# Output projection on the tensor engine split into two half-accumulations over neighbouring slots of the scan

A Trainium2 kernel in raw Bass, reviewed for correctness before it was run.

## The reference

~~~python
import numpy as np
import jax
import jax.numpy as jnp
def _softmax(x, axis=-1):
    return jax.nn.softmax(x, axis=axis)
def _gelu(x):
    return jax.nn.gelu(x, approximate=True)
def _silu(x):
    return jax.nn.silu(x)
def _sigmoid(x):
    return jax.nn.sigmoid(x)
def _layernorm(x, axis=-1, eps=1e-05):
    m = jnp.mean(x, axis=axis, keepdims=True)
    v = jnp.var(x, axis=axis, keepdims=True)
    return (x - m) / jnp.sqrt(v + eps)
def _scatter_add(tgt, idx, src, axis=0):
    return tgt.at[idx].add(src)
def _segment_sum(src, seg, n):
    return jax.ops.segment_sum(src, seg, n)
kernel_name = 'mk_seq_postln_d1_jaxref_r4_ffdbf2'
def setup_inputs(seed: int=0):
    np.random.seed(seed)
    _w = jnp.asarray
    def _L0_attn_setup():
        import jax, jax.numpy as jnp
        import numpy as np
        D_MODEL = 512
        EXPAND = 2
        D_STATE = 128
        D_CONV = 4
        HEADDIM = D_MODEL // 32
        D_INNER = EXPAND * D_MODEL
        NHEADS = D_INNER // HEADDIM
        CONV_DIM = D_INNER + 2 * D_STATE
        D_IN_PROJ = 2 * D_INNER + 2 * D_STATE + NHEADS
        CHUNK = 64
        BATCH, SEQLEN = (1, 1024)
        EPS = 1e-05
        def silu(x):
            return x * jax.nn.sigmoid(x)
        def _causal_decay(dA):
            cs = jnp.cumsum(dA, axis=-1)
            d = cs[..., :, None] - cs[..., None, :]
            c = dA.shape[-1]
            mask = jnp.tril(jnp.ones((c, c), bool))
            return jnp.where(mask, jnp.exp(jnp.where(mask, d, 0.0)), 0.0)
        def _chunked_scan(x, dt, A, B, C):
            b, l, h, p = x.shape
            n = B.shape[-1]
            nc = l // CHUNK
            xc = x.reshape(b, nc, CHUNK, h, p)
            dtc = dt.reshape(b, nc, CHUNK, h)
            Bc = B.reshape(b, nc, CHUNK, n)
            Cc = C.reshape(b, nc, CHUNK, n)
            dA = dtc * A
            dA_cum = jnp.cumsum(dA, axis=2)
            L = _causal_decay(jnp.moveaxis(dA, 2, 3))
            Xdt = xc * dtc[..., None]
            Y_diag = jnp.einsum('bzcn,bzsn,bzhcs,bzshp->bzchp', Cc, Bc, L, Xdt)
            decay_states = jnp.exp(dA_cum[:, :, -1:, :] - dA_cum)
            states = jnp.einsum('bzcn,bzch,bzchp->bzhpn', Bc, decay_states, Xdt)
            chunk_decay = jnp.exp(dA_cum[:, :, -1, :])
            def step(hprev, inp):
                st, dec = inp
                return (hprev * dec[:, :, None, None] + st, hprev)
            init = jnp.zeros((b, h, p, n), x.dtype)
            _, prev = jax.lax.scan(step, init, (jnp.moveaxis(states, 1, 0), jnp.moveaxis(chunk_decay, 1, 0)))
            prev = jnp.moveaxis(prev, 0, 1)
            Y_off = jnp.einsum('bzcn,bzhpn,bzch->bzchp', Cc, prev, jnp.exp(dA_cum))
            return (Y_diag + Y_off).reshape(b, l, h, p)
        key = jax.random.key(seed)
        ks = jax.random.split(key, 8)
        s = 0.02
        u = jax.random.normal(ks[0], (BATCH, SEQLEN, D_MODEL), jnp.float32)
        in_proj_w = jax.random.normal(ks[1], (D_IN_PROJ, D_MODEL), jnp.float32) * s
        conv_w = jax.random.normal(ks[2], (CONV_DIM, D_CONV), jnp.float32) * 0.2
        conv_b = jax.random.normal(ks[3], (CONV_DIM,), jnp.float32) * 0.02
        dt = jnp.exp(jax.random.uniform(ks[4], (NHEADS,)) * (np.log(0.1) - np.log(0.001)) + np.log(0.001))
        dt_bias = dt + jnp.log(-jnp.expm1(-dt))
        A_log = jnp.log(jax.random.uniform(ks[5], (NHEADS,), minval=1.0, maxval=16.0))
        D = jnp.ones((NHEADS,), jnp.float32)
        norm_weight = jnp.ones((D_INNER,), jnp.float32)
        out_proj_w = jax.random.normal(ks[6], (D_MODEL, D_INNER), jnp.float32) * s
        return dict(u=u, in_proj_w=in_proj_w, conv_w=conv_w, conv_b=conv_b, dt_bias=dt_bias, A_log=A_log, D=D, norm_weight=norm_weight, out_proj_w=out_proj_w)
    _L0_attn_in = _L0_attn_setup()
    def _L0_ffn_setup():
        import jax, jax.numpy as jnp
        import numpy as np
        _FP4_LUT = jnp.array([0.0, 0.5, 1.0, 1.5, 2.0, 3.0, 4.0, 6.0, -0.0, -0.5, -1.0, -1.5, -2.0, -3.0, -4.0, -6.0], dtype=jnp.float32)
        GROUP_SIZE = 128
        EPS = 1e-06
        def _dequant_fp4(packed_i32, scales_f16, group_size):
            out_f, in_p = packed_i32.shape
            w = packed_i32.astype(jnp.uint32)
            shifts = jnp.arange(8, dtype=jnp.uint32) * 4
            nib = w[:, :, None] >> shifts & jnp.uint32(15)
            vals = _FP4_LUT[nib.astype(jnp.int32)].reshape(out_f, in_p * 8)
            s = scales_f16.astype(jnp.float32).T
            s_full = jnp.repeat(s, group_size, axis=1)
            return vals * s_full
        key = jax.random.key(seed)
        k1, k2, k3, k4, k5 = jax.random.split(key, 5)
        B, S, H, I = (4, 512, 512, 1408)
        x = jax.random.normal(k1, (B, S, H), dtype=jnp.float32)
        gate_up_packed = jax.random.randint(k2, (2 * I, H // 8), 0, 2147483647, dtype=jnp.int32)
        gate_up_scales = jax.random.uniform(k3, (H // GROUP_SIZE, 2 * I), dtype=jnp.float32).astype(jnp.float16)
        down_packed = jax.random.randint(k4, (H, I // 8), 0, 2147483647, dtype=jnp.int32)
        down_scales = jax.random.uniform(k5, (I // GROUP_SIZE, H), dtype=jnp.float32).astype(jnp.float16)
        return {'x': x, 'gate_up_packed': gate_up_packed, 'gate_up_scales': gate_up_scales, 'down_packed': down_packed, 'down_scales': down_scales}
    _L0_ffn_in = _L0_ffn_setup()
    _d = {'L0_attn_u': _L0_attn_in['u'], 'L0_attn_in_proj_w': _L0_attn_in['in_proj_w'], 'L0_attn_conv_w': _L0_attn_in['conv_w'], 'L0_attn_conv_b': _L0_attn_in['conv_b'], 'L0_attn_dt_bias': _L0_attn_in['dt_bias'], 'L0_attn_A_log': _L0_attn_in['A_log'], 'L0_attn_D': _L0_attn_in['D'], 'L0_attn_norm_weight': _L0_attn_in['norm_weight'], 'L0_attn_out_proj_w': _L0_attn_in['out_proj_w'], 'L0_ffn_gate_up_packed': _L0_ffn_in['gate_up_packed'], 'L0_ffn_gate_up_scales': _L0_ffn_in['gate_up_scales'], 'L0_ffn_down_packed': _L0_ffn_in['down_packed'], 'L0_ffn_down_scales': _L0_ffn_in['down_scales']}
    _x0 = _d['L0_attn_u']
    _d['L0_attn_u'] = jax.random.normal(jax.random.fold_in(jax.random.key(seed), 1), (8, 512, 512), dtype=_x0.dtype)
    del _x0
    return _d
def reference(L0_attn_u, L0_attn_in_proj_w, L0_attn_conv_w, L0_attn_conv_b, L0_attn_dt_bias, L0_attn_A_log, L0_attn_D, L0_attn_norm_weight, L0_attn_out_proj_w, L0_ffn_gate_up_packed, L0_ffn_gate_up_scales, L0_ffn_down_packed, L0_ffn_down_scales):
    def _L0_attn_ref(u, in_proj_w, conv_w, conv_b, dt_bias, A_log, D, norm_weight, out_proj_w):
        import jax, jax.numpy as jnp
        import numpy as np
        D_MODEL = 512
        EXPAND = 2
        D_STATE = 128
        D_CONV = 4
        HEADDIM = D_MODEL // 32
        D_INNER = EXPAND * D_MODEL
        NHEADS = D_INNER // HEADDIM
        CONV_DIM = D_INNER + 2 * D_STATE
        D_IN_PROJ = 2 * D_INNER + 2 * D_STATE + NHEADS
        CHUNK = 64
        BATCH, SEQLEN = (1, 1024)
        EPS = 1e-05
        def silu(x):
            return x * jax.nn.sigmoid(x)
        def _causal_decay(dA):
            cs = jnp.cumsum(dA, axis=-1)
            d = cs[..., :, None] - cs[..., None, :]
            c = dA.shape[-1]
            mask = jnp.tril(jnp.ones((c, c), bool))
            return jnp.where(mask, jnp.exp(jnp.where(mask, d, 0.0)), 0.0)
        def _chunked_scan(x, dt, A, B, C):
            b, l, h, p = x.shape
            n = B.shape[-1]
            nc = l // CHUNK
            xc = x.reshape(b, nc, CHUNK, h, p)
            dtc = dt.reshape(b, nc, CHUNK, h)
            Bc = B.reshape(b, nc, CHUNK, n)
            Cc = C.reshape(b, nc, CHUNK, n)
            dA = dtc * A
            dA_cum = jnp.cumsum(dA, axis=2)
            L = _causal_decay(jnp.moveaxis(dA, 2, 3))
            Xdt = xc * dtc[..., None]
            Y_diag = jnp.einsum('bzcn,bzsn,bzhcs,bzshp->bzchp', Cc, Bc, L, Xdt)
            decay_states = jnp.exp(dA_cum[:, :, -1:, :] - dA_cum)
            states = jnp.einsum('bzcn,bzch,bzchp->bzhpn', Bc, decay_states, Xdt)
            chunk_decay = jnp.exp(dA_cum[:, :, -1, :])
            def step(hprev, inp):
                st, dec = inp
                return (hprev * dec[:, :, None, None] + st, hprev)
            init = jnp.zeros((b, h, p, n), x.dtype)
            _, prev = jax.lax.scan(step, init, (jnp.moveaxis(states, 1, 0), jnp.moveaxis(chunk_decay, 1, 0)))
            prev = jnp.moveaxis(prev, 0, 1)
            Y_off = jnp.einsum('bzcn,bzhpn,bzch->bzchp', Cc, prev, jnp.exp(dA_cum))
            return (Y_diag + Y_off).reshape(b, l, h, p)
        b, l, _ = u.shape
        zxbcdt = u @ in_proj_w.T
        z, xBC, dt_raw = jnp.split(zxbcdt, [D_INNER, D_INNER + CONV_DIM], axis=-1)
        xt = jnp.transpose(xBC, (0, 2, 1))
        conv = jax.lax.conv_general_dilated(xt, conv_w[:, None, :], (1,), [(D_CONV - 1, 0)], dimension_numbers=('NCH', 'OIH', 'NCH'), feature_group_count=CONV_DIM)
        xBC = silu(jnp.transpose(conv + conv_b[None, :, None], (0, 2, 1)))
        x, B, C = jnp.split(xBC, [D_INNER, D_INNER + D_STATE], axis=-1)
        dt = jax.nn.softplus(dt_raw + dt_bias)
        A = -jnp.exp(A_log)
        xh = x.reshape(b, l, NHEADS, HEADDIM)
        y = _chunked_scan(xh, dt, A, B, C)
        y = y + xh * D[:, None]
        y = y.reshape(b, l, D_INNER)
        yg = y * silu(z)
        yn = yg * jax.lax.rsqrt(jnp.mean(yg * yg, axis=-1, keepdims=True) + EPS) * norm_weight
        return yn @ out_proj_w.T
    def _L0_ffn_ref(x, gate_up_packed, gate_up_scales, down_packed, down_scales):
        import jax, jax.numpy as jnp
        import numpy as np
        _FP4_LUT = jnp.array([0.0, 0.5, 1.0, 1.5, 2.0, 3.0, 4.0, 6.0, -0.0, -0.5, -1.0, -1.5, -2.0, -3.0, -4.0, -6.0], dtype=jnp.float32)
        GROUP_SIZE = 128
        EPS = 1e-06
        def _dequant_fp4(packed_i32, scales_f16, group_size):
            out_f, in_p = packed_i32.shape
            w = packed_i32.astype(jnp.uint32)
            shifts = jnp.arange(8, dtype=jnp.uint32) * 4
            nib = w[:, :, None] >> shifts & jnp.uint32(15)
            vals = _FP4_LUT[nib.astype(jnp.int32)].reshape(out_f, in_p * 8)
            s = scales_f16.astype(jnp.float32).T
            s_full = jnp.repeat(s, group_size, axis=1)
            return vals * s_full
        I = gate_up_packed.shape[0] // 2
        w_gu = _dequant_fp4(gate_up_packed, gate_up_scales, GROUP_SIZE)
        w_down = _dequant_fp4(down_packed, down_scales, GROUP_SIZE)
        gate_up = jnp.einsum('bsh,oh->bso', x, w_gu)
        gate, up = (gate_up[..., :I], gate_up[..., I:])
        h = jax.nn.silu(gate) * up
        y = jnp.einsum('bsi,hi->bsh', h, w_down)
        rms = jnp.sqrt(jnp.mean(y * y, axis=-1, keepdims=True) + EPS)
        return y / rms
    x = L0_attn_u
    x = _layernorm(x + _L0_attn_ref(x, L0_attn_in_proj_w, L0_attn_conv_w, L0_attn_conv_b, L0_attn_dt_bias, L0_attn_A_log, L0_attn_D, L0_attn_norm_weight, L0_attn_out_proj_w), axis=-1)
    x = _layernorm(x + _L0_ffn_ref(x, L0_ffn_gate_up_packed, L0_ffn_gate_up_scales, L0_ffn_down_packed, L0_ffn_down_scales), axis=-1)
    return x
_drawn_inputs = setup_inputs
def setup_inputs(seed=0):
    import zlib
    import numpy as np
    out = dict(_drawn_inputs(seed))
    spreads = {'L0_attn_D': (1.0, 0.2), 'L0_attn_norm_weight': (1.0, 0.2)}
    factors = {}
    for name, (base, spread) in spreads.items():
        noise = np.random.default_rng([zlib.crc32(name.encode()), seed]).standard_normal(out[name].shape)
        drawn = base * np.exp(spread * noise) if base else spread * noise
        out[name] = jnp.asarray(drawn.astype(out[name].dtype))
    for name, factor in factors.items():
        out[name] = (out[name] * factor).astype(out[name].dtype)
    return out
~~~

## The kernel before

This version passed the check below.

Parts that the change does not touch are left out, as marked.

~~~python
from contextlib import ExitStack
import numpy as np
import concourse.bass as bass
from concourse import mybir
ALU = mybir.AluOpType
ACT = mybir.ActivationFunctionType
AX = mybir.AxisListType
F32 = mybir.dt.float32
F16 = mybir.dt.float16
BF16 = mybir.dt.bfloat16
I32 = mybir.dt.int32
U16 = mybir.dt.uint16
RMAX = bass.bass_isa.ReduceOp.max
P = 128
NB = 8
L = 512
DM = 512
KT = DM // P
DI = 1024
CT = DI // P
NH = 64
HD = DI // NH
NS = 128
NP = NH // 2
CH = 64
NC = L // CH
NG = 4
LH = L // 2
SLOTS = NC * NG
TT = L // P
TAPS = 4
IN_COLS = NH + 2 * NS + 2 * DI
FI = 1408
FT = FI // P
GU_SCALES = KT * 2 * FI // P
GU_ORDER = [("g", 0), ("g", 2), ("u", 0), ("u", 2), ("g", 1), ("g", 3), ("u", 1), ("u", 3)]
UE = len(GU_ORDER)
UNITS = FT * UE
TILE_UNITS = UNITS // TT
ALL_SCALES = GU_SCALES + FT * DM // P
MAXES_READY, W_SCALED = 2, 6
XB_COLS = NH + 2 * NS + DI
W_BLOCKS = [(0, NH + 2 * NS)] + [(NH + 2 * NS + i * 4 * P, 4 * P) for i in range(2 * DI // (4 * P))]
W_NEEDED = {"dt": 1, "x0": 2, "x4": 3, "z0": 4, "z4": 5}
DT_STEPS = 25
DT_PART = [1, 3, 7, 12, 16]
DT_SLOT = {9: 0, 11: 1, 13: 2, 17: 3, 19: 4}
SPLIT_SLOT = {k + 1: (k,) for k in range(KT)}
DEC = 352
NEG = -1.0e30
LOG1P = [2.0 / (2 * k + 1) for k in range(8)]
HEAD = ["a0", "z1", "z2", "e0", "a1", "e1", "z3", "a2", "e2", "z4", "z5", "z6", "z7"]
TAIL = {"pro": ["x7", "z0"] + HEAD, "body": ["x7", "z0", "o3", "q3"] + HEAD, "last": ["o3", "q3"]}
AUX_ORDER = (0, 2, 1)
NA = len(AUX_ORDER)
PRO_USES = [(0, "dt"), (0, "B"), (0, "C")] + [(0, f"x{i}") for i in range(CT - 1)]
BODY_USES = [(5, "dt"), (7, "B"), (9, "C"), (11, "x0"), (12, "q0"), (14, "o0"), (15, "x1"), (17, "x2"),
             (19, "x3"), (20, "q1"), (22, "o1"), (23, "x4"), (25, "x5"), (27, "x6"), (28, "q2"), (30, "o2")]
LAST_USES = [(12, "q0"), (14, "o0"), (20, "q1"), (22, "o1"), (28, "q2"), (30, "o2")]
CONV_TILES = ["B", "C"] + [f"x{i}" for i in range(CT)]
IN_COL = {"dt": 0, "B": NH, "C": NH + NS}
IN_COL |= {f"x{i}": NH + 2 * NS + i * P for i in range(CT)}
IN_COL |= {f"z{i}": NH + 2 * NS + DI + i * P for i in range(CT)}
def need(eng, sem, value):
    if isinstance(value, int) and value <= 0:
        return
    eng.wait_ge(sem, value)
def banks_of(uses):
    return [i % 2 for i in range(len(uses))]
class Stage:
    def __init__(self, kind, b):
        self.kind = kind
        self.scan = b if kind != "pro" else None
        self.proj = {"pro": 0, "body": b + 1, "last": None}[kind]
        uses = {"pro": PRO_USES, "body": BODY_USES, "last": LAST_USES}
        uses = {k: u + [(SLOTS, name) for name in TAIL[k] if name[0] not in "ae" and name != "q3"] for k, u in uses.items()}
        self.uses, self.tail = uses[kind], TAIL[kind]
        pro, body = [[banks_of(uses[k]).count(i) for i in range(2)] for k in ("pro", "body")]
        self.base = [0, 0] if kind == "pro" else [b * body[i] + pro[i] for i in range(2)]
    def bank(self, name):
        at = [u for _, u in self.uses].index(name)
        banks = banks_of(self.uses)
        count = self.base[banks[at]] + banks[:at].count(banks[at])
        return banks[at], count, count + 1
    def at(self, slot):
        return [u for s, u in self.uses if s == slot]
    def before(self):
        return Stage("pro", 0) if isinstance(self.scan, int) and self.scan == 0 else Stage("body", self.scan - 1)
    def last_z(self):
        found = [self.bank(f"z{i}") for i in (CT - 2, CT - 1)]
        assert found[0][0] != found[1][0]
        return [(bk, full) for bk, _, full in found]
class Period:
    def __init__(self, f, par, at):
        self.f, self.d, self.par = f, f - 1, par
        self.gate, self.down, self.older, self.next = at < NB, 1 <= at <= NB, at >= 2, at + 1 < NB
        self.first = at == 0
    def tiles(self, u, lag):
        at = u - lag
        if self.older and at == 0:
# ... lines 101 to 108 left out
    def hidden(self, m):
        if m == 0:
            return (1 - self.par, FT - 1) if self.down else None
        return (self.par, m - 1) if self.gate else None
def periods(eng, run):
    for at in range(2):
# ... lines 115 to 131 left out
def build(nc, u_t, u_tok, w_in_t, conv_w, conv_b, dt_bias, a_log, d_skip, norm_w, w_out_t,
# ... lines 133 to 135 left out
    with ctx:
        def sem(name):
            return ctx.enter_context(nc.semaphore(name))
        cs_dram = nc.dram_tensor("cs_dram", [nb, 3 * NH, L], BF16, kind="Internal")
        ld_dram = nc.dram_tensor("ld_dram", [nb, 3, CT, NG, 2, L], BF16, kind="Internal")
        e_dram = nc.dram_tensor("e_dram", [nb, NH, L], F32, kind="Internal")
        end_dram = nc.dram_tensor("end_dram", [nb, NH, NC], F32, kind="Internal")
        x1_dram = nc.dram_tensor("x1_dram", [nb * L, DM], F32, kind="Internal")
        gu_dram = nc.dram_tensor("gu_dram", [KT, P, 2 * FI], F16, kind="Internal")
        dn_dram = nc.dram_tensor("dn_dram", [2, P, FT, DM], F16, kind="Internal")
        def keep(name, shape, dt=F32):
            return ctx.enter_context(nc.sbuf_tensor(name, shape, dt))
# ... lines 148 to 158 left out
        def sb(name, shape, dt=F32):
            return p1.enter_context(nc.sbuf_tensor(name, shape, dt))
# ... lines 161 to 230 left out
        def w_src(k, col, n):
            return w_xb[k][:, col:col + n] if col < XB_COLS else w_z[k][:, col - XB_COLS:col - XB_COLS + n]
        p2 = ExitStack()
        def sb2(name, shape, dt=F32):
            return p2.enter_context(nc.sbuf_tensor(name, shape, dt))
# ... lines 236 to 266 left out
        def bank(name):
            return ctx.enter_context(nc.psum_tensor(name, [P, 512], F32))
# ... lines 269 to 301 left out
        u_lo_done = sem("u_lo_done")
        in_full = [sem("in_full0"), sem("in_full1")]
        q3_full = sem("q3_full")
        q3_free = sem("q3_free")
        in_free = [sem("in_free0"), sem("in_free1")]
        tap3 = sem("tap3")
        conv_chain = sem("conv_chain")
# ... lines 309 to 325 left out
        y_done = sem("y_done")
        gate_done = sem("gate_done")
        sq_done = sem("sq_done")
        sum_chain = sem("sum_chain")
# ... lines 330 to 357 left out
        W_STEPS = KT + 2
        N_GW = 16 * (W_STEPS + 3)
        FW_DMA, FW_STEPS = 16 * 4, 4 * KT + 6 * 2
        def fw_dmas(k):
            return 16 * (k // 2 + 1) + 16 * (k >= KT)
        TURN_AT = [12 + TILE_UNITS * i for i in range(KT)]
        TILE_MMS = 3 * FT
        assert UNITS % TT == 0 and 2 * TILE_MMS == 3 * TILE_UNITS
        N_SMALL, N_CONST = 16 * 5, 16 * 17
        PARTS_OUT = 16 * 18
        E_OUT, EBC_IN = 16 * 8, 16 * 8
        SLICE_G, SLICE_D = 2 * FI // NB, DM // NB
        assert SLICE_G == DEC and FT * SLICE_D == 2 * DEC
        fw_units = [("g", i) for i in range(KT)] + [("d", i) for i in range(2)]
        DECODE_AT = {"body": {21: [(0, 0), (0, 1)], 25: [(0, 2), (0, 3)], 27: [(1, 0), (1, 1)], 29: [(1, 2), (1, 3)]},
                     "last": {n: [(n // 4, n % 4)] for n in range(24)}}
        DECODE_LATE = {"body": [2, 3, 4, 5], "last": []}
# ... lines 375 to 380 left out
        def _(sp):
# ... lines 382 to 423 left out
            def load_ebc(b, pair):
                sp.wait_ge(e_out, (b + 1) * E_OUT)
                settled(sp)
                need(sp, y1_done, b * 7 + (2 * pair - 3 if pair >= 2 else 0))
                settled(sp)
                t = slice(pair * 2 * CH, (pair + 1) * 2 * CH)
# ... lines 430 to 450 left out
            def load_fw(b, k):
# ... lines 452 to 455 left out
                if kind == "g":
                    loads = [(words, gu_words[i * P:(i + 1) * P, bass.ds(b * SLICE_G, DEC)])]
                else:
                    cols = bass.ds(b * SLICE_D + i * (SLICE_D // 2), SLICE_D // 2)
                    loads = [(dst.rearrange("p (g n) -> p g n", g=FT), src[:, :, cols])
# ... lines 461 to 484 left out
            def room_free(last):
                for bk, full in last.before().last_z():
                    sp.wait_ge(in_full[bk], full)
                sp.wait_ge(silu_done, nb * 3)
                sp.wait_ge(u_max, nb + 1)
                sp.wait_ge(parts_out, nb * PARTS_OUT)
            def load_weights(step):
                if step < KT:
                    cols = slice(0, SLICE_G * (nb - 1))
                    sp.dma_start(gu_w[:, step, cols], gu_dram[step][:, cols]).then_inc(gw_in, 16)
                else:
                    part, cols = step - KT, slice(0, SLICE_D * (nb - 1))
                    sp.dma_start((dn_hi, dn_lo)[part][:, :, cols], dn_dram[part][:, :, cols]).then_inc(gw_in, 16)
# ... lines 498 to 523 left out
            def body(st):
                b = st.scan
                load_res(b, 0)
                load_res(b, 1)
# ... lines 528 to 550 left out
                            store_x1(b, tt)
                            load_res(b, tt + 2)
                    if "o2" in st.at(n):
                        store_x1(b, 2)
                store_x1(b, 3)
                for k in DECODE_LATE[st.kind]:
                    next_fw(b, k)
            for k in range(KT):
                sp.dma_start(w_xb[k], w_in_t[k * P:(k + 1) * P, 0:XB_COLS]).then_inc(w_xb_in, 16)
            load_u(0, False)
            small = [(scales_once[:, :], all_scales), (cw[:, :, :], conv_w), (cb[:, :], conv_b),
                     (dtbias[:, :], dt_bias), (aneg[:, :], a_log)]
            later = [(dskip[:, :], d_skip), (normw[:, :], norm_w), (ident[:, :], c_ident), (mask[:, :], c_mask), (shift[:, :], c_shift)]
            later += [(rhs_d[6:30, i, j * CT:(j + 1) * CT, :], c_rhs[0:24].rearrange("r (e j) t -> r j e t", j=NG)[:, j])
                      for i in range(2) for j in range(NG)]
            later += [(rhs_d[30:94, i, :, :], c_rhs[24:24 + CH]) for i in range(2)]
            later += [(lhs_d[:94, i, :, :], c_lhs) for i in range(2)]
            for dst, src in small:
                sp.dma_start(dst, src).then_inc(small_in, 16)
            for k in range(KT):
                sp.dma_start(w_z[k], w_in_t[k * P:(k + 1) * P, XB_COLS:IN_COLS]).then_inc(w_z_in[k], 16)
            for dst, src in later:
                if src.dtype == U16:
                    src = src.bitcast(BF16)
                sp.dma_start(dst, src).then_inc(const_in, 16)
            sp.dma_start(w_out[:, :, :], w_out_t.rearrange("(k p) n -> p k n", p=P)).then_inc(w_out_in, 16)
            load_u(1, True)
            sp.wait_ge(const_in, N_CONST)
            store_parts(0)
            load_head(0)
            body(Stage("body", 0))
            with sp.Fori(1, nb - 1) as i:
                body(Stage("body", i))
            body(Stage("last", nb - 1))
            for k in range(2):
                sp.wait_ge(x1_out[k], nb * 32)
            def load_xr(f, tt):
                need(sp, out_out[tt % 2], f * 32 + 16 * (tt // 2))
                settled(sp)
                sp.dma_start(xr[:, tt % 2, :], x1_dram[bass.ds(f * L + tt * P, P), :]).then_inc(xr_in[tt % 2], 16)
            def store_out(f, tt):
                sp.wait_ge(o_done, f * TT + tt + 1)
                settled(sp)
                sp.dma_start(out[bass.ds(f * L + tt * P, P), :], xr[:, tt % 2, :]).then_inc(out_out[tt % 2], 16)
            def ffn(p):
                if p.next:
                    load_xa(p.f + 1)
                if p.down:
                    load_xr(p.d, 0)
                if p.older:
                    store_out(p.d - 1, TT - 1)
                if p.down:
                    load_xr(p.d, 1)
                if p.down:
                    for tt in range(TT - 1):
                        store_out(p.d, tt)
                        if tt < TT - 2:
                            load_xr(p.d, tt + 2)
            periods(sp, ffn)
            for k in range(2):
                sp.wait_ge(out_out[k], nb * 32)
        @block.tensor
        def _(pe):
            mm, tr = nc.tensor.matmul, nc.tensor.transpose
            def project(st, name):
                bk, free, _ = st.bank(name)
                if name == "dt":
                    pe.wait_ge(u_hi_done, (st.proj + 1) * KT)
                    pe.wait_ge(u_lo_done, (st.proj + 1) * KT)
                if st.kind == "pro" and name in W_NEEDED:
                    pe.wait_ge(w_hi_done, KT * W_NEEDED[name])
                    pe.wait_ge(w_lo_done, KT * W_NEEDED[name])
                need(pe, in_free[bk], free)
                col, m = IN_COL[name], (NH if name == "dt" else P)
                passes = [(w_hi, u_hi), (w_hi, u_lo), (w_lo, u_hi)]
                for k in range(KT):
                    for j, (w, u) in enumerate(passes):
                        last = mm(ps_in[bk][0:m, :], w[:, k, col:col + m], u[:, k, :],
                                  start=(k == 0 and j == 0), stop=(k == KT - 1 and j == 2))
                last.then_inc(in_full[bk], 1)
            def square_sum(st, tt):
                pe.wait_ge(sum_chain, (st.scan * NC + 2 * tt + 2) * 3)
                if tt == TT - 1:
                    pe.wait_ge(y1_done, (st.scan + 1) * 7)
                    mm(ps_yo[:, 0:1], ssum[:, tt * P:(tt + 1) * P], ones[:, :], start=True, stop=True).then_inc(q3_full, 1)
                    return
                bk, free, _ = st.bank(f"q{tt}")
                need(pe, in_free[bk], free)
                mm(ps_in[bk][:, 0:1], ssum[:, tt * P:(tt + 1) * P], ones[:, :], start=True, stop=True)\
                    .then_inc(in_full[bk], 1)
            def out_proj(st, tt):
                bk, free, _ = st.bank(f"o{tt}")
                pe.wait_ge(gate_done, st.scan * NC + 2 * tt + 2)
                need(pe, in_free[bk], free)
                for k in range(CT):
                    last = mm(ps_in[bk][:, :], zg[:, k, tt * P:(tt + 1) * P], w_out[:, k, :],
                              start=(k == 0), stop=(k == CT - 1))
                last.then_inc(in_full[bk], 1)
            def use(st, name):
                if name[0] == "q":
                    square_sum(st, int(name[1]))
                elif name[0] == "o":
                    out_proj(st, int(name[1]))
                else:
                    project(st, name)
            def use_in(st, slot):
                for name in st.at(slot):
                    use(st, name)
            def aux(b, c, at):
                use = AUX_ORDER[at]
                need(pe, t_free, (b * NC + c) * NA + at)
                t = slice(c * CH, (c + 1) * CH)
                if use < 2:
                    pe.wait_ge(silu_done, (b + 1) * 3)
                    settled(pe)
                    for k in range(4):
                        last = tr(ps_t[0:CH, k * P:(k + 1) * P], xs[:, 4 * use + k, t], ident[:, :])
                else:
                    mm(ps_t[0:CH, 0:CH], bc[:, 0, t], bc[:, 1, t], start=True, stop=True)
                    last = tr(ps_t[0:CH, CH:CH + NS], bc[:, 0, t], ident[:, :])
                last.then_inc(t_full, 1)
            def exponents(b, n):
                c, g = n // NG, n % NG
                if g == 0:
                    pe.wait_ge(rq_in[c % 2], b * 128 + 32 * (c // 2 + 1))
                need(pe, e_done, b * SLOTS + n - 1)
                mm(ps_d[n % 2][:, :].rearrange("p (k t) -> p k t", k=CT), lhs_d[0:94, c % 2, g, :],
                   rhs_d[0:94, c % 2, g * CT:(g + 1) * CT, :], start=True, stop=True).then_inc(d_full, 1)
            def within(b, n):
                c, g = n // NG, n % NG
                pe.wait_ge(m_done, b * SLOTS + n + 1)
                if g == 0:
                    pe.wait_ge(t_free, (b * NC + c) * NA + 3)
                    need(pe, y_done, b * NC + c)
                for e in range(CT):
                    tile, strip = 2 * g + e // NG, e % NG
                    last = mm(ps_yd[strip * 32:(strip + 1) * 32, tile * CH:(tile + 1) * CH],
                              xpad[:, c % 2, g * CT + e, :], mix[:, g, e, :], start=True, stop=True,
                              tile_position=(0, strip * 32))
                last.then_inc(yd_done, 1)
            def from_before(b, c):
                pe.wait_ge(s_add, b * 14 + 2 * c)
                need(pe, y1_done, b * 7 + c - 1)
                for k in range(CT):
                    last = mm(ps_yo[:, k * CH:(k + 1) * CH], state[:, k * P:(k + 1) * P],
                              bc[:, 1, c * CH:(c + 1) * CH], start=True, stop=True)
                last.then_inc(yo_full, 1)
            def new_state(b, c):
                pe.wait_ge(xe_done, b * SLOTS + NG * c + NG)
                need(pe, s_add, b * 14 + 2 * c)
                need(pe, y1_done, b * 7 + c)
                if c == 0:
                    need(pe, q3_free, b)
                for h2, to in enumerate((ps_s, ps_yo)):
                    rows = slice(h2 * CH, (h2 + 1) * CH)
                    mm(to[:, :].rearrange("p (q d) -> p q d", d=HD), gb[rows, c % 2, CH:CH + NS], xend[rows, :, h2 * HD:(h2 + 1) * HD],
                       start=True, stop=True).then_inc(s_full, 1)
            def turn(f, tiles):
                pe.wait_ge(xa_in, 16 * (f + 1))
                for i in tiles:
                    need(pe, xl_done, f * KT + i - 1)
                    for t in range(TT):
                        last = tr(ps_t2[i % 2][:, t * P:(t + 1) * P], xa[:, t, i * P:(i + 1) * P], ident[:, :])
                    last.then_inc(tr_full, 1)
            def body(st):
                b = st.scan
                for n in range(SLOTS):
                    c, g = n // NG, n % NG
                    if n + 3 < SLOTS:
                        exponents(b, n + 3)
                    if c + 1 < NC and g < NA:
                        aux(b, c + 1, g)
                    if g == 0 and c > 0:
                        new_state(b, c - 1)
                    use_in(st, n)
                    if g % 2 == 1:
                        within(b, n - 1)
                        within(b, n)
                    if g == 1 and c > 0:
                        from_before(b, c)
                tail(st)
            def tail(st):
                if st.kind == "last":
                    pe.wait_ge(e_done, nb * SLOTS)
                    turn(0, range(KT))
                for name in st.tail:
                    if name[0] == "a":
                        aux(st.proj, 0, int(name[1]))
                    elif name[0] == "e":
                        exponents(st.proj, int(name[1]))
                    else:
                        use(st, name)
            pro = Stage("pro", 0)
            use_in(pro, 0)
            pe.wait_ge(const_in, N_CONST)
            tail(pro)
            pe.wait_ge(w_out_done, 1)
            body(Stage("body", 0))
# ... lines 749 to 751 left out
            def gate_up(p, u):
                m, e = divmod(u, UE)
                which, g = GU_ORDER[e]
                need(pe, dve_read if e % 2 else act_read, p.f * (UNITS // 2) + (u - len(ps_gu)) // 2 + 1)
                col = (FI if which == "u" else 0) + m * P
                for j, x in enumerate((xt_hi, xt_lo)):
                    last = mm(ps_gu[u % len(ps_gu)][:, :], gu_w[:, g, col:col + P], x[p.par][:, g, :],
# ... lines 759 to 789 left out
            for name in ("o2", "o3"):
                bk, _, full = end.bank(name)
                pe.wait_ge(in_free[bk], full)
            pe.wait_ge(y_done, nb * NC)
            pe.wait_ge(q3_free, nb)
# ... lines 795 to 797 left out
        def _(act):
            ac = nc.scalar.activation
            def split_hi(b, before, tiles):
                act.wait_ge(u_scale, (b + 1) * 5)
                if before is not None:
                    for bk, count in before.last_z():
                        act.wait_ge(in_full[bk], count)
                for k in tiles:
                    ac(u_hi[:, k, :], u32[:, k, :], ACT.Identity, scale=uscale[:, 0:1]).then_inc(u_hi_done, 1)
            def take_dt(st):
                bk, _, full = st.bank("dt")
                act.wait_ge(in_full[bk], full)
                need(act, dt_dve, st.proj * DT_STEPS)
                for h in range(2):
                    last = ac(dta[h * NH:(h + 1) * NH, :], ps_in[bk][0:NH, h * LH:(h + 1) * LH], ACT.Identity,
                              bias=dtbias[:, 0:1], scale=uundo[0:NH, 0:1])
                last.then_inc(in_free[bk], 1)
            def exp_dt(b):
                act.wait_ge(dt_dve, b * DT_STEPS + 1)
# ... lines 817 to 825 left out
            def take_conv(st, name):
                m = CONV_TILES.index(name)
                bk, _, full = st.bank(name)
                act.wait_ge(in_full[bk], full)
                need(act, silu_done, st.proj * 3)
                ac(pre[:, m, :], ps_in[bk][:, :], ACT.Identity, bias=cb[:, m:m + 1], scale=cws[:, m, 3:4])\
                    .then_inc(tap3, 1)
            def silu_all(st):
                b = st.proj
                bk, _, count = st.bank(CONV_TILES[-1])
                act.wait_ge(in_free[bk], count)
                need(act, t_full, b * NC * NA)
                need(act, yo_full, b * 7)
# ... lines 839 to 842 left out
            def take_z(st, name):
                bk, _, full = st.bank(name)
                act.wait_ge(in_full[bk], full)
                if st.kind == "pro" and name == "z0":
                    act.wait_ge(w_lo_done, KT * len(W_BLOCKS))
                if st.kind == "body" and name == "z0":
                    ob, _, ofull = st.bank("o3")
                    act.wait_ge(in_full[ob], ofull)
                    act.wait_ge(sq_done, (st.scan + 1) * NC)
                ac(zg[:, int(name[1]), :], ps_in[bk][:, :], ACT.Silu, scale=uundo[:, 0:1]).then_inc(in_free[bk], 1)
            def use_in(st, slot):
                for name in st.at(slot):
                    if name == "dt":
                        take_dt(st)
                    elif name in CONV_TILES:
                        take_conv(st, name)
            def aux(b, c, at):
                use = AUX_ORDER[at]
                act.wait_ge(t_full, (b * NC + c) * NA + at + 1)
                if use < 2:
                    if use == 0:
                        need(act, yd_done, b * SLOTS + NG * (c - 1))
                        need(act, xe_done, b * SLOTS + NG * (c - 1))
                    for h2 in range(2):
                        rows = slice(h2 * CH, (h2 + 1) * CH)
                        src = ps_t[0:CH, :].rearrange("p (q h d) -> p q h d", h=2, d=HD)[:, :, h2, :]
                        last = ac(xpad[rows, c % 2, 16 * use:16 * use + 16, h2 * HD:(h2 + 1) * HD], src, ACT.Copy)
                else:
                    need(act, m_done, b * SLOTS + NG * (c - 1))
                    need(act, s_full, b * 14 + 2 * max(c - 1, 0))
# ... lines 873 to 875 left out
            def square(b, c):
                act.wait_ge(gate_done, b * NC + c + 1)
                need(act, sum_chain, (b * NC + c) * 3)
                ac(sq[:, :, :], zg[:, :, c * CH:(c + 1) * CH], ACT.Square).then_inc(sq_done, 1)
# ... lines 880 to 884 left out
            def body(st):
                b = st.scan
                for n in range(SLOTS):
                    c, g = n // NG, n % NG
# ... lines 889 to 902 left out
                tail(st)
            def turn(f, par, tiles):
                for i in tiles:
                    act.wait_ge(tr_full, f * KT + i + 1)
                    if i == 0:
                        need(act, gu_full, (f - 1) * UNITS)
                    ac(xt_hi[par][:, i, :], ps_t2[i % 2][:, :], ACT.Copy, scale=1024.0).then_inc(xh_done, 1)
            def tail(st):
                if st.kind == "last":
                    act.wait_ge(dt_dve, nb * DT_STEPS)
                    turn(0, 0, range(KT))
                    square(st.scan, NC - 1)
                order = list(st.tail)
                if "z3" in order:
                    order.remove("z3")
                    order.insert(order.index("z4"), "z3")
                for name in order:
                    if name in CONV_TILES:
                        take_conv(st, name)
                        if st.kind == "body":
                            square(st.scan, NC - 1)
                        silu_all(st)
                    elif name[0] == "a":
                        aux(st.proj, 0, int(name[1]))
                    elif name[0] == "e":
                        exp_group(st.proj, int(name[1]))
                    elif name[0] == "z":
                        take_z(st, name)
# ... lines 931 to 963 left out
            def read(p, u):
# ... lines 965 to 974 left out
                elif e == 4:
                    dst = gate_part
                    need(act, part_done, (at - 2) * 2 + 1)
                else:
                    dst = up_part
                    need(act, part_done, (at - 1) * 2)
                ch = (FT if which == "u" else 0) + m
                ac(dst[:, i, :], ps_gu[u % len(ps_gu)][:, :], ACT.Identity, scale=gs[:, g, ch:ch + 1]).then_inc(act_read, 1)
            def silu(p, m):
# ... lines 984 to 1000 left out
            def ffn(p):
                for u in range(UNITS):
# ... lines 1003 to 1010 left out
                    if e == 6 and p.hidden(m):
                        hidden_hi(p, m)
                    for d, tt in p.tiles(u, 0):
                        squares(d, tt)
                    if p.next and u - 2 in TURN_AT:
# ... lines 1016 to 1019 left out
        def _(dve):
# ... lines 1021 to 1025 left out
            def scale_u(b, before):
                ch = Chain(dve, u_scale, 5, b)
                dve.wait_ge(u_all, b + 1)
                if before is not None:
                    for bk, count in before.last_z():
                        dve.wait_ge(in_free[bk], count)
                ch.step(v.tensor_scalar(utmp[:, 0:1], umax_all[:, :], 1e-30, None, ALU.max))
                ch.step(v.tensor_scalar(utmp[:, 1:2].bitcast(I32), utmp[:, 0:1].bitcast(I32), 0x7F800000, None,
# ... lines 1034 to 1038 left out
                ch.end()
            def split_lo(b, tiles):
                for k in tiles:
                    dve.wait_ge(u_hi_done, b * KT + k + 1)
                    v.scalar_tensor_tensor(u_lo[:, k, :], u32[:, k, :], uscale[:, 0:1], u_hi[:, k, :],
                                           ALU.mult, ALU.subtract).then_inc(u_lo_done, 1)
            def taps(st, name):
# ... lines 1046 to 1049 left out
                for j, k in enumerate((2, 1, 0)):
# ... lines 1051 to 1053 left out
                    ins = v.scalar_tensor_tensor(pre[:, m, d:L], ps_in[bk][:, 0:L - d], cws[:, m, k:k + 1],
                                                 pre[:, m, d:L], ALU.mult, ALU.add)
                    ins.then_inc(conv_chain if j < 2 else in_free[bk], 1)
            def dt_first(st):
                bk, free, _ = st.bank("dt")
                dve.wait_ge(in_free[bk], free + 1)
                need(dve, dt_act, st.proj * 2)
                v.scalar_tensor_tensor(dtb[:, :], dta[:, :], -1.0, dta[:, :], ALU.mult, ALU.min).then_inc(dt_dve, 1)
            def dt_second(b, part):
# ... lines 1063 to 1076 left out
                elif part == 3:
# ... lines 1078 to 1080 left out
                    ch.step(v.tensor_scalar(dtb[:, :], dtd[:, :], aneg[:, 0:1], None, ALU.mult))
                else:
                    need(dve, ends_done, b)
                    ch.step(v.tensor_tensor_scan(dte[:, :], mask[:, :], dtb[:, :], 0.0, ALU.mult, ALU.add))
# ... lines 1085 to 1131 left out
            def add_state(b, c, h2):
# ... lines 1133 to 1136 left out
                if c == 0:
                    need(dve, yo_full, b * 7)
                    v.tensor_copy(part(state[:, :]), new).then_inc(s_add, 1)
                else:
                    dve.wait_ge(sd_done, b * 6 + c)
                    dve.wait_ge(yo_full, b * 7 + c)
# ... lines 1143 to 1160 left out
            def mean_square(st, tt):
                if tt == TT - 1:
                    full, count, free, src = q3_full, st.scan + 1, q3_free, ps_yo
                else:
                    bk, _, count = st.bank(f"q{tt}")
                    full, free, src = in_full[bk], in_free[bk], ps_in[bk]
                dve.wait_ge(full, count)
                need(dve, rinv_done, st.scan * TT)
                v.tensor_scalar(msv[:, tt:tt + 1], src[:, 0:1], 1.0 / DI, 1e-5, ALU.mult, ALU.add).then_inc(free, 1)
            def norm_tile(st, tt):
                b = st.scan
                bk, _, full = st.bank(f"o{tt}")
                i = tt % 2
                ch = Chain(dve, ln_chain, 12, b)
                ch.k = 3 * tt
                dve.wait_ge(in_full[bk], full)
                dve.wait_ge(rinv_done, b * TT + tt + 1)
                dve.wait_ge(res_in[i], b * 32 + 16 * (tt // 2) + 16)
                v.scalar_tensor_tensor(res[:, i, :], ps_in[bk][:, :], rinv[:, tt:tt + 1], res[:, i, :],
                                       ALU.mult, ALU.add).then_inc(in_free[bk], 1)
                dve.wait_ge(in_free[bk], full)
                ch.step(v.bn_stats(bn[:, i, :], res[:, i, :]), settled)
                ch.step(v.bn_aggr(mv[:, i, :], bn[:, i, :]))
                v.tensor_scalar(mv[:, i, 1:2], mv[:, i, 1:2], 1e-5, None, ALU.add).then_inc(ln_chain, 1)
            def norm_tile_end(st, tt):
                b, i = st.scan, tt % 2
                dve.wait_ge(rstd_done, b * TT + tt + 1)
                v.tensor_scalar(res[:, i, :], res[:, i, :], mv[:, i, 0:1], rstd[:, i:i + 1],
                                ALU.subtract, ALU.mult).then_inc(x1_done, 1)
            def use_in(st, slot):
                for name in st.at(slot):
                    if name in CONV_TILES:
                        taps(st, name)
                    elif name[0] == "q":
                        mean_square(st, int(name[1]))
                    elif name[0] == "o":
                        if int(name[1]) == TT - 1:
                            mean_square(st, TT - 1)
                        norm_tile(st, int(name[1]))
            def turn(f, par, tiles):
                for i in tiles:
                    dve.wait_ge(xh_done, f * KT + i + 1)
                    v.scalar_tensor_tensor(xt_lo[par][:, i, :], ps_t2[i % 2][:, :], 1024.0, xt_hi[par][:, i, :],
                                           ALU.mult, ALU.subtract).then_inc(xl_done, 1)
            def body(st):
                b = st.scan
                mixing(b, 0)
                mixing(b, 1)
# ... lines 1209 to 1319 left out
            def read(p, u):
# ... lines 1321 to 1324 left out
                acc = {1: gate_sum, 3: up_sum, 5: gate_part, 7: up_part}[e][:, p.buf(m), :]
                ch = (FT if which == "u" else 0) + m
                v.scalar_tensor_tensor(acc, ps_gu[u % len(ps_gu)][:, :], gs[:, g, ch:ch + 1], acc, ALU.mult, ALU.add)\
                    .then_inc(dve_read, 1)
# ... lines 1329 to 1360 left out
            def ffn(p):
                for u in range(UNITS):
# ... lines 1363 to 1365 left out
                    if e == 5 and p.hidden(m):
                        hidden(p, m)
                    for d, tt in p.tiles(u, 3):
                        mean_square2(d, tt)
                    for d, tt in p.tiles(u, 7):
                        residual(d, tt)
                    for d, tt in p.tiles(u, 9):
                        spread(d, tt)
                    for d, tt in p.tiles(u, 13):
                        normed(d, tt)
                    if p.next and u - 5 in TURN_AT:
# ... lines 1377 to 1379 left out
        def _(pool):
# ... lines 1381 to 1402 left out
            def skip_term(b, c):
                pool.wait_ge(silu_done, (b + 1) * 3)
                need(pool, gate_done, b * NC + c - 1)
                g_.tensor_tensor(y[:, c % 2, :, :], xs[:, :, c * CH:(c + 1) * CH],
                                 dskip[:, :].unsqueeze(2).broadcast_to([P, CT, CH]), ALU.mult).then_inc(xd_done, 1)
            def gate(st, c):
                b, t = st.scan, slice(c * CH, (c + 1) * CH)
                pool.wait_ge(y_done, b * NC + c + 1)
                if c == 0:
                    for bk, count in st.before().last_z():
                        pool.wait_ge(in_free[bk], count)
                g_.tensor_tensor(zg[:, :, t], y[:, c % 2, :, :], zg[:, :, t], ALU.mult).then_inc(gate_done, 1)
            def sum_squares(b, c):
                t = slice(c * CH, (c + 1) * CH)
# ... lines 1417 to 1422 left out
            def root(st, tt):
                if tt == TT - 1:
                    pool.wait_ge(q3_free, st.scan + 1)
                else:
                    bk, _, count = st.bank(f"q{tt}")
                    pool.wait_ge(in_free[bk], count)
                g_.tensor_tensor(rinv[:, tt:tt + 1], msv[:, tt:tt + 1], half[:, :], ALU.pow).then_inc(rinv_done, 1)
            def ln_root(b, tt):
                pool.wait_ge(ln_chain, b * 12 + 3 * tt + 3)
                g_.tensor_tensor(rstd[:, tt % 2:tt % 2 + 1], mv[:, tt % 2, 1:2], half[:, :], ALU.pow).then_inc(rstd_done, 1)
            def body(st):
                b = st.scan
                skip_term(b, 0)
                for n in range(SLOTS):
# ... lines 1437 to 1488 left out
            def ffn(p):
                for u in range(UNITS):
                    m, e = divmod(u, UE)
                    for d, tt in p.tiles(u, 3):
                        root_of_y(d, tt)
                    for d, tt in p.tiles(u, 11):
                        root_of_var(d, tt)
                    if p.gate and e == 5:
# ... lines 1497 to 1502 left out
def kernel(L0_attn_u, L0_attn_in_proj_w, L0_attn_conv_w, L0_attn_conv_b, L0_attn_dt_bias, L0_attn_A_log,
# ... lines 1504 to 1512 left out
    args = [nc.dram_tensor(n, a.shape, mybir.dt.from_np(a.dtype), kind="ExternalInput").ap() for n, a in arrays.items()]
    args.append(nc.dram_tensor("out", [NB * L, DM], F32, kind="ExternalOutput").ap())
# ... lines 1515 to 1517 left out
def lay_out(u, w_in, conv_w, conv_b, dt_bias, a_log, d, norm_w, w_out, gu, gu_s, dn, dn_s):
# ... lines 1519 to 1544 left out
    return {
# ... lines 1546 to 1551 left out
        "a_log": c(np.tile(a_log[heads], 2)[:, None]),
# ... lines 1553 to 1569 left out
~~~

## The change

The eight matmuls of an output-projection tile form one long burst on the tensor engine inside a single slot of the scan. The change gives `out_proj` a `tiles` argument, so that the first four K tiles are issued at the end of the previous slot's `use_in` and the last four in the tile's own slot. The waits on `gate_done` and `in_free` go with the first half and the `in_full` increment with the second. The PSUM accumulation group stays open between the halves, so the scan's own matmuls are delayed less by each burst.

~~~diff
--- before.py
+++ after.py
@@ -637,16 +637,18 @@
                 bk, free, _ = st.bank(f"q{tt}")
                 need(pe, in_free[bk], free)
                 mm(ps_in[bk][:, 0:1], ssum[:, tt * P:(tt + 1) * P], ones[:, :], start=True, stop=True)\
                     .then_inc(in_full[bk], 1)
-            def out_proj(st, tt):
+            def out_proj(st, tt, tiles=range(CT)):
                 bk, free, _ = st.bank(f"o{tt}")
-                pe.wait_ge(gate_done, st.scan * NC + 2 * tt + 2)
-                need(pe, in_free[bk], free)
-                for k in range(CT):
+                if 0 in tiles:
+                    pe.wait_ge(gate_done, st.scan * NC + 2 * tt + 2)
+                    need(pe, in_free[bk], free)
+                for k in tiles:
                     last = mm(ps_in[bk][:, :], zg[:, k, tt * P:(tt + 1) * P], w_out[:, k, :],
                               start=(k == 0), stop=(k == CT - 1))
-                last.then_inc(in_full[bk], 1)
+                if CT - 1 in tiles:
+                    last.then_inc(in_full[bk], 1)
             def use(st, name):
                 if name[0] == "q":
                     square_sum(st, int(name[1]))
                 elif name[0] == "o":
@@ -654,9 +656,15 @@
                 else:
                     project(st, name)
             def use_in(st, slot):
                 for name in st.at(slot):
-                    use(st, name)
+                    if name[0] == "o":
+                        out_proj(st, int(name[1]), range(CT // 2, CT))
+                    else:
+                        use(st, name)
+                for name in st.at(slot + 1):
+                    if name[0] == "o":
+                        out_proj(st, int(name[1]), range(CT // 2))
             def aux(b, c, at):
                 use = AUX_ORDER[at]
                 need(pe, t_free, (b * NC + c) * NA + at)
                 t = slice(c * CH, (c + 1) * CH)
~~~

## The check

The check is the build for the chip, then a run in the instruction-level simulator with its race detector on. The run must end, and the outputs must be finite and agree with the reference within bounds. The ways it can end:

A. it passes
B. a data race: two accesses to the same memory (SBUF, PSUM or DRAM) that nothing orders, a PSUM bank conflict among them
C. a semaphore race: a wait that different increments can meet, or an increment or clear that is not ordered with a wait and can change what the wait sees
D. deadlock or hang: instructions wait on each other for ever, whether the build finds the cycle, the simulator stops, or the run times out
E. NaN or inf turns up in an output or on the way
F. wrong values: finite, but they differ from the reference by more than the check allows
G. a read of memory that was never written or still holds another tile's data, or an access out of bounds
H. the build refuses the kernel: no space, an operand or instruction that the hardware rules do not allow, or a check of the builder such as low-precision accumulation
I. the chip stops the program with an error

## The review, before the run

**Halves of o0, o1 and o2.** They are listed at slots 14, 22 and 30, so their first halves run at slots 13, 21 and 29.
- Flags: `start=(k == 0)` falls in the first half and `stop=(k == CT - 1)` in the second, so each pair is one group. `in_full` rises once per tile, from the last matmul.
- Bank: by `banks_of`, in a body stage o0 is use 5 (bank 1), o1 use 10 (bank 0) and o2 use 15 (bank 1). Nothing else is issued to that bank between the halves. `exponents`, `aux`, `within`, `from_before` and `new_state` write `ps_d`, `ps_t`, `ps_yd`, `ps_yo` and `ps_s`.
- `gate_done`: q0, q1 and q2 at slots 12, 20 and 28 already wait for `sum_chain` of the same chunks. Those sums follow the gate, so the earlier wait adds no new dependency.
- `in_free`: in a body stage the previous users of those banks are x0 (slot 11), x3 (slot 19) and x6 (slot 27). Their matmuls are issued two slots earlier, so DVE can release them.
- Reads: DVE reads the bank only after `in_full`, so a half sum is never seen. The new z tiles are written to `zg` only after o3's `in_full`, as before.

**Prologue.** `use_in(pro, 0)` now also looks at slot 1. Every `PRO_USES` entry is at slot 0, so nothing is added.

**o3, the place that deserves the least trust.** The tail's uses are also stored in `self.uses`, under slot `SLOTS`: `u + [(SLOTS, name) for name in TAIL[k] if name[0] not in "ae" and name != "q3"]`. o3 passes that filter in "body" and in "last". `SLOTS` is 8 × 4 = 32. The PE loop `for n in range(SLOTS)` reaches n = 31, and the new `for name in st.at(slot + 1)` then reads `st.at(32)`. That list contains "o3", so `out_proj(st, 3, range(CT // 2))` is issued inside slot 31.

Take stage body 0, n = 31 (c = 7, g = 3).
- The half contains k = 0, so PE executes `pe.wait_ge(gate_done, st.scan * NC + 2 * tt + 2)`, that is `gate_done >= 8`.
- Pool's eighth increment comes from `gate(st, 7)`, after `pool.wait_ge(y_done, b * NC + c + 1)`, that is `y_done >= 8`.
- The y of chunk 7 needs the `ps_yd` products of slots 28 to 31. In PE's body `use_in(st, n)` precedes `within(b, n - 1)` and `within(b, n)`. At n = 31 those two calls issue slots 30 and 31, and PE has not reached them.
- PE therefore waits on the gate of chunk 7, which waits on PE's own later matmuls. `gate_done` stays at 7 or below.

The next wait would also be impossible in this stage. o3 is use 18, in bank 0.
- The prologue leaves base 10 for that bank, and nine earlier body uses make `free` = 19.
- The ninth of them is x7, which PE projects only in `tail`, so `in_free[0]` can reach only 18.

The old code met o3 only through `tail`, after all the `within` calls and after x7 and z0. The tail still calls `use(st, "o3")`, which issues all eight matmuls with `start` on k = 0. The extra half is thus redundant as well as blocking, though on a chip that repetition alone would leave the values right. The last stage would stop on the same `gate_done` wait.

**Other outcomes.** No shape, dtype or allocation changes, so a build refusal is unlikely. The split groups have no competing writer, so a data race or a wrong value before slot 31 of the first scan is unlikely. The raw semaphore program builds, and the simulator should find every engine waiting in the first batch.

Chances: A 2%, B 1%, C 1%, D 94%, E 0%, F 1%, G 0%, H 1%, I 0%.

Forecast: D

## The result

The version deadlocked.

~~~text
DeadlockException: Deadlock detected!
simulate(): machine quiescent with 9 timeline(s) still parked — deadlock:
  core 0 I-10934: parked on SemWait { wait: SyncWait { sync_type: semaphore, id: 157, ant_name: Some("yd_done"), wait_mode: sem_ge_imm, wait_value: Some(32), wait_reg: None }, receive_overhead_ns: 11 }
  core 0 I-14812: parked on SemWait { wait: SyncWait { sync_type: semaphore, id: 165, ant_name: Some("y_done"), wait_mode: sem_ge_imm, wait_value: Some(8), wait_reg: None }, receive_overhead_ns: 35 }
  core 0 I-14814: parked on DeviceAcquire { device: Engine { engine: Pool, component: WAIT_STAGE }, role: OTHER, parts: DeviceParts { mask: 65535, mode: 0 } }
  core 0 I-14816: parked on DeviceAcquire { device: Engine { engine: Pool, component: WAIT_STAGE }, role: OTHER, parts: DeviceParts { mask: 65535, mode: 0 } }
  core 0 I-14818: parked on DeviceAcquire { device: Engine { engine: Pool, component: WAIT_STAGE }, role: OTHER, parts: DeviceParts { mask: 65535, mode: 0 } }
  core 0 I-14820: parked on DeviceAcquire { device: Engine { engine: Pool, component: WAIT_STAGE }, role: OTHER, parts: DeviceParts { mask: 65535, mode: 0 } }
  core 0 I-2371: parked on SemWait { wait: SyncWait { sync_type: semaphore, id: 166, ant_name: Some("gate_done"), wait_mode: sem_ge_imm, wait_value: Some(8), wait_reg: None }, receive_overhead_ns: 12 }
  core 0 I-288: parked on SemWait { wait: SyncWait { sync_type: semaphore, id: 172, ant_name: Some("x1_done"), wait_mode: sem_ge_imm, wait_value: Some(3), wait_reg: None }, receive_overhead_ns: 0 }
  core 0 I-7748: parked on SemWait { wait: SyncWait { sync_type: semaphore, id: 140, ant_name: Some("in_full0"), wait_mode: sem_ge_imm, wait_value: Some(19), wait_reg: None }, receive_overhead_ns: 4 }
  Core 0: DVE waits for PE, PE waits for PL, PL waits for DVE.
  The program has branches, so an instruction said to be still to come may never run.
  Core 0: DVE is stuck at I-10934 (EventSemaphore, just before kernel.py:1168): yd_done (Sem157) is 30 and must be >= 32. PE I-2384 (Matmult, kernel.py:695) would add 1, but comes 12 instructions after I-2371, where PE is stuck; 65 more instructions would add to it.
  Core 0: PE is stuck at I-2371 (EventSemaphore, just before kernel.py:647): gate_done (Sem166) is 7 and must be >= 8. PL I-14812 (TensorTensor, kernel.py:1422) would add 1, but PL is stuck at it; 16 more instructions would add to it.
[cut]
~~~

## The repair

A later version passed the same check. Against the failing version:

~~~diff
--- before.py
+++ after.py
@@ -655,19 +655,19 @@
                     out_proj(st, int(name[1]))
                 else:
                     project(st, name)
             def use_in(st, slot):
                 for name in st.at(slot):
                     if name[0] == "o":
                         out_proj(st, int(name[1]), range(CT // 2, CT))
                     else:
                         use(st, name)
-                for name in st.at(slot + 1):
+                for name in st.at(slot + 1) if slot + 1 < SLOTS else []:
                     if name[0] == "o":
                         out_proj(st, int(name[1]), range(CT // 2))
             def aux(b, c, at):
                 use = AUX_ORDER[at]
                 need(pe, t_free, (b * NC + c) * NA + at)
                 t = slice(c * CH, (c + 1) * CH)
                 if use < 2:
                     pe.wait_ge(silu_done, (b + 1) * 3)
                     settled(pe)
~~~

## Why

**The fault.** The new `use_in` looks one slot ahead with `for name in st.at(slot + 1):`, and nothing bounds `slot + 1`. The PE loop is `for n in range(SLOTS)`, and `SLOTS` is 8 × 4 = 32. In trip n = 31 the lookup is therefore `st.at(32)`.

That list is not empty. `Stage` files the tail's uses under the same number: `[(SLOTS, name) for name in TAIL[k] if name[0] not in "ae" and name != "q3"]`. "o3" passes this filter in both "body" and "last". So trip 31 runs `out_proj(st, 3, range(CT // 2))`, and because 0 is in that range, PE executes the wait `pe.wait_ge(gate_done, st.scan * NC + 2 * tt + 2)`. In scan 0 with tt = 3 the value is 8.

**Code order on each engine.**
- PE: in trip 31, `use_in(st, n)` stands before `within(b, n - 1)` and `within(b, n)`. Those two calls are slots 30 and 31, and each adds 1 to `yd_done`. The wait comes first, and the increments it depends on come after it on the same engine.
- DVE: it waits for `yd_done` at 32. The lines around that wait are left out, but the tool gives 30 present and 32 needed, which is slots 0 to 29 done.
- Pool: `gate(st, c)` waits for `y_done` at `b * NC + c + 1`, which is 8 for chunk 7, and only its `tensor_tensor` raises `gate_done` to 8.

PE needs `gate_done` to go from 7 to 8. Pool needs `y_done` at 8, which the tool lays to DVE. DVE needs `yd_done` to go from 30 to 32, and PE would supply that only after the wait it is standing at. This is the tool's line "DVE waits for PE, PE waits for PL, PL waits for DVE".

The other parked entries follow from this cycle. The wait for `in_full0` at 19 matches x7, which PE projects only in `tail`: base 10 plus eight earlier bank-0 uses gives 18, and x7 is the next. The wait for `x1_done` at 3 depends on DVE, which raises it in `norm_tile_end`. Four Pool entries are queued for Pool's wait stage.

A second impossible wait stood behind the first. For o3, `need(pe, in_free[bk], free)` has `free` = 19, and the nineteenth release belongs to x7. The run never got that far.

**The repair.** Its one changed line, `for name in st.at(slot + 1) if slot + 1 < SLOTS else []:`, keeps the lookahead out of the tail's entries. In trip 31 PE then goes straight on to the two `within` calls. The tail issues all eight matmuls of o3 through `use(st, name)`, as it did before the change.

This is a cure, not a silenced check: the half of o3 whose wait could not be met, and which duplicated work the tail already does, is no longer emitted. The split of o0, o1 and o2 is unchanged between the failing and the passing version, so the open accumulation group, the `tiles` argument and the earlier waits in slots 13, 21 and 29 were not at fault.

**Not settled.** The run stopped in the first scan, so the same stop in later scans and in the last stage follows from the code but was not run. Whether the split makes the kernel faster is not shown.

## On a chip

It would hang on a chip as well: PE, Pool and DVE would each wait for a semaphore value that only another of them, stuck in turn, can produce. This rests on the code and on the Trainium skill's page "Debugging Trainium Hangs", which names an unsatisfiable set of semaphore waits as a cause of kernel hangs; nothing was run on a chip.

## The review in hindsight

The review named the right letter and the right cycle. The deciding step was to ask what `st.at(slot + 1)` returns in the last trip: "the new `for name in st.at(slot + 1)` then reads `st.at(32)`. That list contains "o3"". It came from reading the constructor, where the tail's uses are filed under `SLOTS`, and not only the slot numbers in `BODY_USES`.

The second step was to place `use_in(st, n)` before the `within` calls of the same trip. The tool bears out both numbers it leads to: `gate_done` at 7 against 8, and `yd_done` at 30 because slots 30 and 31 were not issued. The `in_free` argument, a needed 19 with at most 18 reachable, agrees with the code, but the run stopped before that wait.

One remark has no support from any run: that the repeated first half alone "would leave the values right". No run tested it, and the forecast did not rest on it. The checks of the o0, o1 and o2 halves are borne out by the later version, which keeps them and passes.

## What to carry to other kernels

When a loop over a schedule gains a lookahead such as `slot + 1`, work out what the lookup returns in the last trip; an index one past the loop may be a key that the table uses for something else, here the tail. When work that begins with a wait is moved earlier on an engine, list what that same engine still has to issue and check that none of it feeds the wait, directly or through other engines. Do this for the last trip separately, because the middle trips can all be sound, as the halves of o0 to o2 were here.
